# A change to a kernel

A Trainium2 kernel in raw Bass. Each change is traced through the code before it is run; then its result is given, and at the end why.

## The inputs

The reference program's inputs, by name, type and shape:

~~~text
L0_attn_x: float32 [2, 2048, 256]
L0_attn_means: float32 [8, 256]
L0_attn_prompt_weight: float32 [16, 256]
L0_attn_x_proj_weight: float32 [64, 256]
L0_attn_dt_projs_weight: float32 [256, 32]
L0_attn_dt_projs_bias: float32 [256]
L0_attn_A_logs: float32 [256, 16]
L0_attn_Ds: float32 [256]
L0_ffn_w_gate: float32 [256, 8]
L0_ffn_w1: float32 [8, 256, 512]
L0_ffn_w3: float32 [8, 256, 512]
L0_ffn_w2: float32 [8, 512, 256]
~~~

## The kernel

This version passes the check below. Parts that the changes do not touch are left out, as marked.

~~~python
from contextlib import ExitStack
import concourse.bass as bass
from concourse import mybir
F32 = mybir.dt.float32
U32 = mybir.dt.uint32
I32 = mybir.dt.int32
ALU = mybir.AluOpType
ACT = mybir.ActivationFunctionType
AX = mybir.AxisListType.X
P = 128
BATCH, LEN, D = 2, 2048, 256
TOK = BATCH * LEN
NT = TOK // P
KC = D // P
NB = 8
NS, DTR = 16, 32
NX = DTR + 2 * NS
E, H = 8, 512
HC = H // P
ROWW = D + 2
FT = (2 * TOK) // P + E - 1
FTP = FT + 1
CH = 512
NCH = TOK // CH
CPB = LEN // CH
TPC = CH // P
DG = 32
G = D // DG
NH = 4
RING = 4
# ... lines 31 to 33 left out
EPS_LN, EPS_NORM = 1e-5, 1e-12
BIG = 3.0e38
def program(nc, x_in, means_in, prompt_in, xproj_in, dtw_in, dtb_in, alog_in, ds_in, gate_in, w1_in, w3_in, w2_in, out):
    with ExitStack() as ctx:
        def sb(name, shape, dt=F32):
            return ctx.enter_context(nc.sbuf_tensor(name, shape, dt))
# ... lines 40 to 45 left out
        bc_d = dram("bc_d", [NCH, 2 * NS, CH])
        dd_d = dram("dd_d", [NCH * D, 2 * CH])
        acc_d = dram("acc_d", [TOK, D])
        y_d = dram("y_d", [TOK + P, D])
        ring = sb("ring", [P, RING, NH, CH])
        bc = sb("bc", [P, 2, 2, NH, CH])
        late = sb("late", [P, 2 * 2 * CH + 2 * TPC * D])
        dd = late[:, 0:2048].rearrange("p (s r c) -> p s r c", s=2, r=2)
        w1 = sb("w1", [P, E * KC * H])
        w3 = sb("w3", [P, E * KC * H])
        w2x = sb("w2x", [P, NT * ROWW])
        w2 = w2x[:, 0:E * HC * D]
        row = w2x[:, :].rearrange("p (t c) -> p t c", c=ROWW)
        row_u = row.bitcast(U32)
        ya = late[:, 2048:3072].rearrange("p (t c) -> p t c", t=TPC)
        yb = late[:, 3072:4096].rearrange("p (t c) -> p t c", t=TPC)
        idb = sb("idb", [P, TPC], U32)
        ids = sb("ids", [P, NT], U32)
        state = sb("state", [P, G * NH])
        keep = sb("keep", [P, NCH])
        aneg = sb("aneg", [P, G * NH])
        ident = sb("ident", [P, P])
        fold = sb("fold", [P, DG])
        y1 = sb("y1", [P, P])
        meta = sb("meta", [P, SPI, 2])
        etab = sb("etab", [1, FTP], I32)
        pool = sb("pool", [P, 5128])
        xr = pool[:, 0:512].rearrange("p (s c) -> p s c", s=2)
        xt = pool[:, 512:1024].rearrange("p (s c) -> p s c", s=2)
        sg = pool[:, 1024:2048].rearrange("p (s c) -> p s c", s=2)
        ht = pool[:, 2048:2560]
        ye = pool[:, 2560:3072].rearrange("p (s c) -> p s c", s=2)
# ... lines 78 to 84 stand in the diff
        prep = [prep_buffers(pool, late[:, 3072:3584], osort[0]),
                prep_buffers(flat, flat[:, 5128:5640], osort[1])]
        ut = [v.rearrange("p (k c) -> p k c", k=KC) for v in (pool[:, 1032:2056], flat[:, 1032:2056], flat[:, 6144:7168])]
# ... lines 88 to 94 stand in the diff
        hi_c = sb("hi_c", [NB, NCH])
        prob2 = sb("prob2", [P, NT])
        pos_a = sb("pos_a", [P, NT], U32)
        pos_1 = sb("pos_1", [P, NT], U32)
        pos_2 = sb("pos_2", [P, NT], U32)
        xin = ring[:, :, :, :].rearrange("p a b c -> p (a b c)").rearrange("p (t c) -> p t c", c=D)
        tmp = bc[:, :, :, :, :].rearrange("p a b c d -> p (a b c d)")
        room = [[tmp, 0, 2 * 2 * NH * CH], [late, 0, 4096]]
        def cut(n, parts=P):
            r = room[0] if room[0][1] + n <= room[0][2] else room[1]
            a = r[1]
            r[1] += n
            assert r[1] <= r[2]
            return r[0][0:parts, a:a + n]
        xnT = cut(2 * KC * CH).rearrange("p (s k c) -> p s k c", s=2, k=KC)
        lg = cut(NT * 16).rearrange("p (t c) -> p t c", c=16)
        pad = cut(ROWW)
# ... lines 112 to 124 stand in the diff
        km8 = cut(NB)
        mk = cut(2 * NT * NB).rearrange("p (a t k) -> p a t k", a=2, k=NB)
        o1 = cut(NT * NB).rearrange("p (t k) -> p t k", k=NB)
        o2 = cut(NT * NB).rearrange("p (t k) -> p t k", k=NB)
        sc = cut(NT * NB).rearrange("p (t k) -> p t k", k=NB)
# ... lines 130 to 158 left out
        xpnat = cut(D, NX)
        dtnat = cut(KC * DTR).rearrange("p (k r) -> p k r", k=KC)
# ... lines 161 to 165 left out
        pb = ps("pb", 1024)
        fa = [ps("fa0", 512), ps("fa1", 512)]
        fb = [ps("fb0", 512), ps("fb1", 512)]
        pz = fb[1]
        pt = ps("pt", 512)
        py = ps("py", 512)
# ... lines 172 to 182 stand in the diff
        out_ready out_put ye_put yb_put parts_in0 parts_in1 parts_in2 parts_in3 parts_in4 parts_in5 parts_in6
        parts_in7""".split()
        S = {n: sem(n) for n in names}
        x_sem = [S["x_in0"], S["x_in1"]]
# ... lines 187 to 189 left out
        def apart(eng):
            eng.sem_inc(S["passed"], 1)
# ... lines 192 to 194 left out
        def _(sp):
            x_v = x_in.rearrange("b (q j p) d -> (b q) p j d", p=P, j=TPC)
            for h in range(2):
                sp.dma_start(xin[:, TPC * h:TPC * h + TPC, :], x_v[h]).then_inc(x_sem[h], 16)
            with sp.Fori(1, NCH // 2) as i:
                for h in range(2):
                    sp.wait_ge(x_sem[h], 16 * i)
                    apart(sp)
                    sp.dma_start(xin[:, bass.ds(8 * i + 4 * h, TPC), :],
                                 x_v[bass.ds(2 * i + h, 1), :, :, :].rearrange("o p j d -> (o p) j d")).then_inc(x_sem[h], 16)
            sp.wait_ge(S["pad_ready"], 3)
            sp.dma_start(xe_d.rearrange("(t p) c -> p t c", p=P),
                         pad.rearrange("p (o c) -> p o c", o=1).to_broadcast([P, FTP, ROWW])).then_inc(S["pad_put"], 16)
            sp.dma_start(y_d[0:TOK, :].rearrange("(t p) c -> p t c", p=P),
                         pad[:, 0:D].rearrange("p (o c) -> p o c", o=1).to_broadcast([P, NT, D])).then_inc(S["pad_put"], 16)
            with sp.Fori(0, E) as e:
                for w, src in ((w1, w1_in), (w3, w3_in)):
                    sp.dma_start(w[:, bass.ds(e * (KC * H), KC * H)].rearrange("p (k h) -> p k h", k=KC),
                                 src[bass.ds(e, 1), :, :].rearrange("o (k p) h -> (o p) k h", p=P)).then_inc(S["w13_in"], 16)
            xs_v = xs_d.rearrange("(q j p) c -> q p j c", p=P, j=TPC)
            def load_sorted(c):
                sp.wait_ge(S[f"xs_put{c // CPB}"], 16 * NT // BATCH)
                if c >= 2:
                    sp.wait_ge(S["pr_tr"], c - 1)
                    sp.wait_ge(S["pr_ids"], c - 1)
                sp.dma_start(prep[c % 2]["xsr"], xs_v[c]).then_inc(S[f"xs_in{c % 2}"], 16)
            load_sorted(0)
            acc_v = acc_d.rearrange("(q j p) d -> q p j d", p=P, j=TPC)
            for q in range(NCH):
                sp.wait_ge(S["acc_ready"], q + 2)
                sp.dma_start(acc_v[q], xin[:, TPC * q:TPC * q + TPC, :]).then_inc(S["acc_put"], 16)
            def store_dd(c):
                for h in range(KC):
# ... lines 228 to 233 stand in the diff
                    apart(sp)
                    sp.wait_ge(S["dbu_done"], 2 * (unit_index(c, g) - 1))
                apart(sp)
                for q in range(P // DG):
                    sp.dma_start(dd[DG * q:DG * q + DG, g % 2, :, :].rearrange("p k c -> p (k c)"),
                                 dd_d[bass.ds(unit_index(c, g) * DG, DG), :]).then_inc(dd_in[g % 2], 16)
            def load_bc(c, parity, quarters=range(P // DG)):
                for q in quarters:
                    for r in range(2):
                        n = r * NS + NH * q
                        src = bc_d[bass.ds(c, 1), n:n + NH, :].rearrange("o n c -> o (n c)").to_broadcast([DG, NH * CH])
                        sp.dma_start(bc[DG * q:DG * q + DG, parity, r, :, :] if isinstance(parity, int) else
                                     bc[DG * q:DG * q + DG, bass.ds(parity, 1), r, :, :], src).then_inc(S["bc_in"], 16)
            def load_w2():
                for e in range(E):
                    sp.dma_start(w2[:, e * HC * D:(e + 1) * HC * D].rearrange("p (k d) -> p k d", k=HC),
                                 w2_in[e].rearrange("(k p) d -> p k d", p=P)).then_inc(S["w2_in"], 16)
            sp.wait_ge(S["acc_put"], 16 * NCH)
            load_sorted(1)
            xe_v = xe_d.rearrange("(t p) c -> t p c", p=P)
            def load_tile(j, parity, slot):
                v = xe_v[bass.ds(j, 1), :, :].rearrange("o p c -> (o p) c")
# ... lines 256 to 261 stand in the diff
                if c == NCH - 2:
                    sp.wait_ge(S["pr_tr"], NCH - 1)
                    sp.wait_ge(S["pr_ids"], NCH - 1)
                    sp.wait_ge(S["xe_put1"], 16 * NT)
                    sp.wait_ge(S["xe_put2"], 16 * NT)
# ... lines 267 to 275 stand in the diff
                        sp.wait_ge(S[f"dd_put0{h}"], 16)
                    load_dd(0, 0)
                    load_dd(0, 1)
# ... lines 279 to 285 stand in the diff
                        load_dd(c, s)
                    if s == 3:
                        if not isinstance(c, int):
                            sp.wait_ge(S["hc_done"], G * c)
                            apart(sp)
                        sp.wait_ge(S["bc_in"], 128 * (c + 1))
                        if not isinstance(c, int):
                            apart(sp)
                    j = SPI * c + 1 + s
                    sp.wait_ge(S["xtr_done"], j)
                    if not isinstance(c, int):
                        apart(sp)
                    load_tile(j + 1, s % 2, (s + 2) % SPI)
                    if 3 <= s < 3 + P // DG:
                        load_bc((c + 1) % NCH, (c + 1) % 2, [s - 3])
            turn(0)
            with sp.Fori(1, NCH) as c:
                turn(c)
# ... lines 304 to 307 left out
            parts = [slice(TPC * D * q, TPC * D * q + TPC * D) for q in range(NCH)]
# ... lines 309 to 325 left out
        def _(po):
            po.memset(ident[:, :], 0.0).then_inc(S["pool_step"], 1)
# ... lines 328 to 330 left out
            po.affine_select(out=ident[:, :], in_=ident[:, :], compare_op=ALU.not_equal, fill=1.0, base=0,
                             pattern=[[-1, P]], channel_multiplier=1).then_inc(S["pool_const"], 1)
            for q in range(P // DG):
                po.affine_select(out=fold[:, :], in_=fold[:, :], compare_op=ALU.not_equal, fill=1.0, base=-DG * q,
                                 pattern=[[-1, DG]], channel_multiplier=1).then_inc(S["pool_step"], 1)
                po.wait_ge(S["pool_step"], 4 + q)
            po.affine_select(out=tri, in_=tri, compare_op=ALU.is_gt, fill=0.0, base=0,
                             pattern=[[1, P]], channel_multiplier=-1).then_inc(S["pool_const"], 1)
            po.iota(row_u.bitcast(I32)[:, :, D:D + 1], [[P, NT], [0, 1]], base=0, channel_multiplier=1).then_inc(S["pool_const"], 1)
            po.iota(pad.bitcast(I32)[:, D:D + 1], [[0, 1]], base=TOK, channel_multiplier=1).then_inc(S["pad_ready"], 1)
            po.iota(km8, [[1, NB]], base=-NB, channel_multiplier=0, allow_small_or_imprecise_dtypes=True).then_inc(S["pool_const"], 1)
            po.iota(jt, [[1, FTP]], base=0, channel_multiplier=0, allow_small_or_imprecise_dtypes=True).then_inc(S["pool_const"], 1)
            po.iota(c512, [[CH, NCH]], base=0, channel_multiplier=0, allow_small_or_imprecise_dtypes=True).then_inc(S["pool_const"], 1)
            po.iota(iota512[:, :], [[1, CH]], base=0, channel_multiplier=0, allow_small_or_imprecise_dtypes=True).then_inc(S["pool_const"], 1)
# ... lines 345 to 355 stand in the diff
            po.wait_ge(S["ffn_pos_ready"], 1)
            po.wait_ge(S["probs_ready"], 2)
            po.wait_ge(S["pad_put"], 32)
            for t in range(NT):
# ... lines 360 to 363 left out
            po.tensor_copy(row[:, :, D + 1], prob2[:, :]).then_inc(S["pool_const"], 1)
            po.wait_ge(S["pool_const"], 8)
            for t in range(NT):
                scatter(xe_d, pos_2, t, S["xe_put2"])
            def add_expert(j, slot, parity):
                po.wait_ge(S["ye_done"], j + 2)
                if not isinstance(j, int):
                    apart(po)
                po.wait_ge(S["ye_put"], 16 * (j + 1))
                apart(po)
                po.indirect_dma_start(y_d[:, :], bass.IndirectOffsetOnAxis(ap=meta.bitcast(U32)[:, slot, 0:1], axis=0),
                                      ye[:, parity, :], None, compute_op=ALU.add).then_inc(S["ye_put"], 16)
            def add_scan(c, n):
                po.wait_ge(S["yb_done"], c + 1)
                apart(po)
                po.indirect_dma_start(acc_d[:, :], bass.IndirectOffsetOnAxis(ap=idb[:, n:n + 1], axis=0), yb[:, n, :], None,
                                      compute_op=ALU.add).then_inc(S["yb_put"], 16)
            po.wait_ge(S["acc_put"], 16 * NCH)
            po.wait_ge(S["yb_put"], 16)
            def turn(c):
                for s in range(SPI):
# ... lines 385 to 387 left out
                    else:
                        apart(po)
                        c_rows = bc[:, bass.ds(c % 2, 1), 1, :, :].rearrange("p o n c -> p (o n c)")
                    r = ring[:, s % RING, :, :].rearrange("p n c -> p (n c)")
                    po.tensor_tensor(r, r, c_rows, ALU.mult).then_inc(S["hc_done"], 1)
# ... lines 393 to 395 left out
            turn(0)
            with po.Fori(1, NCH) as c:
                turn(c)
# ... lines 399 to 407 left out
        def _(ac):
            n_const = 0
            for dst, src in ((mnat, means_in), (pnat, prompt_in), (xpnat, xproj_in),
                             (dtnat, dtw_in.rearrange("(k p) r -> p k r", p=P)),
                             *((dtb[:, k:k + 1], dtb_in[P * k:P * k + P].rearrange("(p o) -> p o", o=1)) for k in range(KC)),
                             (wg[:, :, NB:2 * NB], gate_in.rearrange("(k p) e -> p k e", p=P)),
                             (dsb, ds_in.rearrange("(o d) -> o d", o=1).to_broadcast([P, D]))):
                ac.dma_start(dst, src).then_inc(S["const_in"], 16)
                n_const += 16
            for q in range(P // DG):
                ac.dma_start(aneg[DG * q:DG * q + DG, :].rearrange("p (g n) -> p g n", g=G),
                             alog_in.rearrange("(g d) (q n) -> q d g n", d=DG, n=NH)[q]).then_inc(S["const_in"], 16)
                n_const += 16
            assert n_const == 16 * CONST_LOADS
            ac.wait_ge(S["const_in"], n_const)
            ac.wait_ge(S["norm_sq"], 1)
            ac.activation(mrec, msum, ACT.Sqrt).then_inc(S["norm_sqrt"], 1)
            ac.wait_ge(S["small_tr"], 1)
            ac.copy(xprojT[:, :, :].rearrange("p k c -> p (k c)"), pt[:, 0:128]).then_inc(S["small_cp"], 1)
# ... lines 427 to 445 stand in the diff
            ac.activation(pr, pr, ACT.Exp).then_inc(S["exp_gap"], 1)
            ac.activation(aneg[:, :], aneg[:, :], ACT.Exp).then_inc(S["aneg_exp"], 1)
            def take_u(c):
                ac.wait_ge(S["pr_tr"], c + 1)
                if c >= 3:
                    ac.wait_ge(S["pr_x"], c - 2)
                    ac.wait_ge(S["pr_du"], KC * (c - 2))
                for k in range(KC):
                    ac.copy(ut[c % 3][:, k, :], rows_ps[c % 2][k]).then_inc(S["pr_ut"], 1)
            def take_x(c):
# ... lines 456 to 469 stand in the diff
            def softplus_exp(c):
                for h in range(KC):
                    e = prep[c % 2]["el"][h]
                    ac.wait_ge(S["pr_ab"], KC * c + h + 1)
                    ac.activation(e, e, ACT.Exp, scale=-1.0).then_inc(S["pr_ex"], 1)
            def softplus_ln(c):
                for h in range(KC):
                    e = prep[c % 2]["el"][h]
                    ac.wait_ge(S["pr_ex"], KC * c + h + 1)
                    ac.activation(e, e, ACT.Ln, bias=1.0).then_inc(S["pr_ln"], 1)
            def exps(c, g):
# ... lines 481 to 487 left out
                for n in range(NH):
                    ins = ac.activation(ring[:, g % RING, n, :], dd[:, g % 2, 0, :], ACT.Exp,
                                        scale=aneg[:, NH * g + n:NH * g + n + 1])
                ins.then_inc(S["exp_done"], 1)
            def take_y(c, g, last=False):
# ... lines 493 to 498 left out
                ac.copy(ya[:, :, DG * g:DG * g + DG], pz[:, 384:512].rearrange("p (j d) -> p j d", j=TPC)).then_inc(S["ya_done"], 1)
            def hand_over(c):
                ac.wait_ge(S["ya_done"], G * (c + 1))
                ac.wait_ge(S["yb_put"], 64 * c + 16)
                ac.copy(idb[:, :], ids[:, c * TPC:c * TPC + TPC] if isinstance(c, int) else ids[:, bass.ds(c * TPC, TPC)]).then_inc(S["idb_done"], 1)
                ac.wait_ge(S["idb_done"], c + 1)
                ac.copy(yb[:, :, :].rearrange("p t c -> p (t c)"), ya[:, :, :].rearrange("p t c -> p (t c)")).then_inc(S["yb_done"], 1)
            def take_sum(c, g):
# ... lines 507 to 510 left out
                ac.copy(y1[:, :], pz[:, 256:384]).then_inc(S["y1_done"], 1)
# ... lines 512 to 522 left out
            def evac_xt(j, parity):
                ac.wait_ge(S["xtr_done"], j + 1)
                ac.copy(xt[:, parity, :], pt[:, 0:D]).then_inc(S["xt_done"], 1)
            def tanh(j, parity):
                ac.wait_ge(S["a_done"], j + 1)
                ac.activation(sg[:, parity, :], fa[parity][:, :], ACT.Tanh, scale=0.5).then_inc(S["tanh_done"], 1)
            def evac_ht(j):
                ac.wait_ge(S["htr_done"], j + 1)
                ac.copy(ht, pt[:, :]).then_inc(S["ht_done"], 1)
            def evac_y(j, parity, slot):
                ac.wait_ge(S["w2_done"], j + 1)
                if not isinstance(j, int) or j >= 2:
# ... lines 535 to 541 stand in the diff
            evac_xt(1, 1)
            def take_units(c, k):
                if k >= 3:
                    take_y(c, k - 3)
                elif not (isinstance(c, int) and c == 0):
# ... lines 547 to 552 left out
            def turn(c):
# ... lines 554 to 564 left out
            turn(0)
            with ac.Fori(1, NCH) as c:
                turn(c)
# ... lines 568 to 579 left out
            evac_y(FT - 1, (FT - 1) % 2, (FT - 1) % SPI)
        @block.vector
        def _(ve):
            chained = [0]
            def link(ins, base=0):
# ... lines 585 to 590 stand in the diff
            ve.memset(ones, 1.0)
            ve.memset(state[:, :], 0.0)
            ve.memset(cpT[:, :], 0.0)
            link(ve.memset(keep[:, :], 1.0))
            ve.memset(keep[:, CPB:CPB + 1], 0.0).then_inc(S["dve_const"], 1)
            ve.wait_ge(S["const_in"], 16 * CONST_LOADS)
            ve.tensor_tensor_reduce(mjunk, mnat, mnat, 1.0, 0.0, ALU.mult, ALU.add, msum).then_inc(S["norm_sq"], 1)
            ve.wait_ge(S["norm_sqrt"], 1)
            link(ve.tensor_scalar(mrec, mrec, EPS_NORM, None, ALU.max))
# ... lines 600 to 635 stand in the diff
            def over_t(v):
                return v.rearrange("p (o k) -> p o k", o=1).to_broadcast([P, NT, NB])
            def first_largest(src, top, onehot):
                link(ve.tensor_reduce(top, src, AX, ALU.max))
                link(ve.tensor_tensor(eq, src, over_k(top), ALU.is_equal))
# ... lines 641 to 649 stand in the diff
            link(ve.reciprocal(rn, rn))
            link(ve.tensor_tensor(sc, lg[:, :, 0:NB], over_k(rn), ALU.mult))
            first_largest(sc, mx, mk[:, 0, :, :])
            ve.engine_nop().then_inc(S["masks_ready"], 1)
            first_largest(lg[:, :, NB:2 * NB], m1, o1)
            link(ve.scalar_tensor_tensor(l2, o1, -BIG, lg[:, :, NB:2 * NB], ALU.mult, ALU.add))
# ... lines 656 to 660 left out
            def running_sum(a):
                link(ve.tensor_tensor_scan(cs[:, a:a + half], ones[:, 0:half], cn[:, a:a + half], 0.0, ALU.mult, ALU.add))
                link(ve.tensor_tensor(ex[:, a:a + half], cs[:, a:a + half], cn[:, a:a + half], ALU.subtract))
            ve.wait_ge(S["ranks_ready"], 1)
            link(ve.tensor_copy(tiles_last(cn, 0), pb[:, half:2 * half].rearrange("p (b i k) -> p b k i", **by_i)))
            running_sum(0)
            link(ve.tensor_tensor(adr[:, 0, :, :].rearrange("p (b i) k -> p b i k", b=BATCH),
                                  pb[:, 0:half].rearrange("p (b i k) -> p b i k", **by_i),
                                  ex[:, 0:half].rearrange("p (b k i) -> p b i k", **by_i), ALU.add))
            link(ve.tensor_tensor(adr[:, 0, :, :], adr[:, 0, :, :], mk[:, 0, :, :], ALU.mult))
            link(ve.tensor_reduce(posf, adr[:, 0, :, :], AX, ALU.add))
            ve.tensor_copy(pos_a[:, :], posf).then_inc(S["pos_ready"], 1)
            first_largest(l2, m2, o2)
            ve.tensor_tensor(pr, m2, m1, ALU.subtract).then_inc(S["gap_ready"], 1)
            link(ve.tensor_tensor(mk[:, 1, :, :], o1, o2, ALU.add))
            ve.engine_nop().then_inc(S["masks_ready"], 1)
            ve.wait_ge(S["exp_gap"], 1)
            link(ve.tensor_scalar(mx, pr, 1.0, None, ALU.add))
            link(ve.reciprocal(mx, mx))
            ve.tensor_copy(row[:, :, D + 1], mx).then_inc(S["probs_ready"], 1)
            ve.tensor_tensor(prob2[:, :], pr, mx, ALU.mult).then_inc(S["probs_ready"], 1)
            ve.wait_ge(S["ranks_ready"], 2)
            link(ve.tensor_copy(tiles_last(cn, 1), pb[:, 3 * half:4 * half].rearrange("p (i k) -> p k i", k=NB)))
            running_sum(half)
            start = tiles_last(ex, 1)[:, :, 0]
            link(ve.tensor_tensor(tl, tiles_last(cs, 1)[:, :, NT - 1], start, ALU.subtract))
            link(ve.tensor_scalar(tli.bitcast(I32), tl, float(P - 1), None, ALU.add))
            link(ve.tensor_scalar(tli.bitcast(I32), tli.bitcast(I32), P.bit_length() - 1, None, ALU.arith_shift_right))
            link(ve.tensor_copy(tl, tli.bitcast(I32)))
            link(ve.tensor_tensor_scan(ct, ones[:, 0:NB], tl, 0.0, ALU.mult, ALU.add))
# ... lines 691 to 713 left out
            def cluster_rows(c):
                if c >= 2:
                    ve.wait_ge(S["pr_x"], c - 1)
                if c:
                    ve.wait_ge(S["pr_os"], c)
                osort = prep[c % 2]["osort"]
                link(ve.tensor_scalar(over, iota512[:, :], hi_c[:, c:c + 1], None, ALU.is_ge))
                ve.scalar_tensor_tensor(osort, iota512[:, :], lo_c[:, c:c + 1], over, ALU.is_ge, ALU.subtract).then_inc(S["pr_os"], 1)
# ... lines 722 to 724 left out
            with ve.Fori(0, NCH) as q:
                x_q = xin[:, bass.ds(TPC * q, TPC), :]
                ve.wait_ge(S["acc_ready"], q + 1)
                link(ve.tensor_tensor(skip, row[:, bass.ds(TPC * q, TPC), 0:D],
                                      dsb.rearrange("p (o d) -> p o d", o=1).to_broadcast([P, TPC, D]), ALU.mult), q)
                ve.tensor_tensor(x_q, x_q, skip, ALU.add).then_inc(S["acc_ready"], 1)
            assert chained[0] - before_acc == 1
            chained[0] = before_acc + NCH
            ve.wait_ge(S["acc_ready"], NCH + 1)
            ve.wait_ge(S["aneg_exp"], 1)
            ve.tensor_scalar(aneg[:, :], aneg[:, :], -1.0, None, ALU.mult).then_inc(S["aneg_exp"], 1)
            def take_ids(c):
                ve.wait_ge(S[f"xs_in{c % 2}"], 16 * (c // 2 + 1))
                ve.tensor_copy(ids[:, TPC * c:TPC * c + TPC], prep[c % 2]["xsr"].bitcast(U32)[:, :, D]).then_inc(S["pr_ids"], 1)
            def prepare(c):
                buf = prep[c % 2]
                if c + 1 < NCH:
                    take_ids(c + 1)
                for h in range(KC):
                    ve.wait_ge(S["pr_ab"], KC * c + h + 1)
                    if c >= 2:
                        ve.wait_ge(S[f"dd_put{c % 2}{h}"], 16 * (c // 2))
                    ve.tensor_scalar(buf["dd"][h][:, 0, :], delta_ps[h][:, :], dtb[:, h:h + 1], 0.0, ALU.add,
                                     ALU.max).then_inc(S["pr_re"], 1)
                if c + 2 < NCH:
                    cluster_rows(c + 2)
                for h in range(KC):
                    n = KC * c + h
                    delta, du = buf["dd"][h][:, 0, :], buf["dd"][h][:, 1, :]
                    ve.wait_ge(S["pr_ln"], n + 1)
                    ve.wait_ge(S["pr_re"], n + 1)
                    ve.tensor_tensor(delta, delta, buf["el"][h], ALU.add).then_inc(S["pr_de"], 1)
                    ve.wait_ge(S["pr_de"], n + 1)
                    ve.wait_ge(S["pr_ut"], KC * (c + 1))
                    ve.tensor_tensor(du, delta, ut[c % 3][:, h, :], ALU.mult).then_inc(S["pr_du"], 1)
            def unit(c, g, parity):
                u = unit_index(c, g)
                ve.wait_ge(dd_in[g % 2], 64 * (c * (G // 2) + g // 2 + 1))
                for half2 in range(2):
# ... lines 764 to 767 left out
                    ve.tensor_tensor(pb[:, :].rearrange("p (n c) -> p n c", n=2),
                                     dd[:, g % 2, 1, :].rearrange("p (o c) -> p o c", o=1).to_broadcast([P, 2, CH]),
                                     b_rows, ALU.mult).then_inc(S["dbu_done"], 1)
# ... lines 771 to 773 left out
                    for m in range(2):
                        n = 2 * half2 + m
                        r = ring[:, g % RING, n, :]
                        ve.tensor_tensor_scan(r, r, pb[:, CH * m:CH * m + CH], state[:, NH * g + n:NH * g + n + 1],
                                              ALU.mult, ALU.add).then_inc(S["scan_done"], 1)
                ve.wait_ge(S["scan_done"], 4 * u + 4)
                ve.tensor_copy(state[:, NH * g:NH * g + NH], ring[:, g % RING, :, CH - 1]).then_inc(S["h_ready"], 1)
# ... lines 781 to 783 left out
            def silu(j, parity):
                ve.wait_ge(S["tanh_done"], j + 1)
                s = sg[:, parity, :]
                ve.scalar_tensor_tensor(s, s, 1.0, fa[parity][:, :], ALU.add, ALU.mult).then_inc(S["s1_done"], 1)
                ve.wait_ge(S["s1_done"], j + 1)
                ve.wait_ge(S["b_done"], j + 1)
                ve.scalar_tensor_tensor(s, s, 0.5, fb[0][:, :], ALU.mult, ALU.mult).then_inc(S["silu_done"], 1)
            silu(0, 0)
            def turn(c):
                if not isinstance(c, int):
                    ve.wait_ge(S["h_ready"], G * c)
                    ve.tensor_scalar(state[:, :], state[:, :], keep[:, bass.ds(c, 1)], None, ALU.mult).then_inc(S["keep_done"], 1)
# ... lines 796 to 800 left out
            turn(0)
            with ve.Fori(1, NCH) as c:
                turn(c)
            for j in REST:
                silu(j, j % 2)
            for q in range(NCH):
                a, b = [w[:, TPC * D * q:TPC * D * q + TPC * D] for w in (w1, flat)]
                ve.wait_ge(S[f"parts_in{q}"], 32)
                ve.tensor_tensor(a, a, b, ALU.add).then_inc(S["out_ready"], 1)
        @block.tensor
        def _(pe):
            pe.wait_ge(S["const_in"], 16 * CONST_LOADS)
            pe.wait_ge(S["pool_const"], 1)
            pe.wait_ge(S["norm_ready"], 1)
            for k in range(KC):
                cols = slice(P * k, P * k + P)
                pe.transpose(pt[:, NX * k:NX * k + NX], xpnat[:, cols], ident[0:NX, 0:NX])
# ... lines 818 to 826 stand in the diff
            pe.wait_ge(S["cp_ready"], 1)
            def turn_tokens(q):
                h = q % 2
# ... lines 830 to 850 stand in the diff
                masks = mk[:, kind, :, :].rearrange("p t k -> p (t k)")
                pe.matmul(pb[:, 512 * kind:512 * kind + 256], tri, masks, start=True, stop=True)
                pe.matmul(pb[:, 512 * kind + 256:512 * kind + 512], ones[:, 0:P], masks, start=True,
                          stop=True).then_inc(S["ranks_ready"], 1)
            def turn_rows(c):
                pe.wait_ge(S[f"xs_in{c % 2}"], 16 * (c // 2 + 1))
                if c == 0:
                    pe.wait_ge(S["ln_ev"], 2 * NCH)
                elif c == 1:
                    pe.wait_ge(S["ffn_pos_ready"], 1)
                else:
                    pe.wait_ge(S["pr_ut"], KC * (c - 1))
                for t in range(TPC):
                    for k in range(KC):
                        ins = pe.transpose(rows_ps[c % 2][k][:, P * t:P * t + P], prep[c % 2]["xsr"][:, t, P * k:P * k + P],
                                           ident[:, :])
                ins.then_inc(S["pr_tr"], 1)
            def project(c):
                buf = prep[c % 2]
                pe.wait_ge(S["pr_ut"], KC * (c + 1))
# ... lines 871 to 888 stand in the diff
                if not (isinstance(c, int) and c == 0 and g == 0):
                    pe.wait_ge(S["y1_done"], u)
                for n in range(NH):
                    for q in range(TPC):
                        ins = pe.matmul(pz[DG * q:DG * q + DG, 256:384], fold[:, :], ring[:, g % RING, n, P * q:P * q + P],
                                        start=(n == 0), stop=(n == NH - 1), tile_position=(0, DG * q))
                ins.then_inc(S["sum_done"], 1)
            def turn_y(c, g):
# ... lines 897 to 900 left out
                pe.transpose(pz[:, 384:512], y1[:, :], ident[:, :]).then_inc(S["ytr_done"], 1)
# ... lines 902 to 909 left out
            def turn_x(j, parity, landed):
                pe.wait_ge(xr_in[parity], landed)
                for k in range(KC):
                    ins = pe.transpose(pt[:, P * k:P * k + P], xr[:, parity, P * k:P * k + P], ident[:, :])
                ins.then_inc(S["xtr_done"], 1)
            def expert_of(j):
                apart(pe)
                return pe.value_load(etab[0:1, bass.ds(j, 1)], min_val=0, max_val=E - 1)
            def up(j, parity, e):
                pe.wait_ge(S["xt_done"], j + 1)
                for w, dst, done in ((w1, fa[parity], S["a_done"]), (w3, fb[0], S["b_done"])):
                    if w is w3 and not (isinstance(j, int) and j == 0):
                        pe.wait_ge(S["silu_done"], j)
                    for k in range(KC):
                        ins = pe.matmul(dst[:, :], xt[:, parity, P * k:P * k + P],
                                        w[:, bass.ds(e * (KC * H) + H * k, H)], start=(k == 0), stop=(k == KC - 1))
                    ins.then_inc(done, 1)
            def turn_h(j, parity):
                pe.wait_ge(S["silu_done"], j + 1)
                for k in range(HC):
                    ins = pe.transpose(pt[:, P * k:P * k + P], sg[:, parity, P * k:P * k + P], ident[:, :])
                ins.then_inc(S["htr_done"], 1)
            def down(j, e):
                pe.wait_ge(S["ht_done"], j + 1)
                for k in range(HC):
                    ins = pe.matmul(py[:, 0:D], ht[:, P * k:P * k + P],
                                    w2[:, bass.ds(e * (HC * D) + D * k, D)], start=(k == 0), stop=(k == HC - 1))
                ins.then_inc(S["w2_done"], 1)
            pe.wait_ge(S["pr_de"], KC * NCH)
            pe.wait_ge(S["pr_xd"], NCH)
            pe.wait_ge(S["w13_in"], 16 * 2 * E)
# ... lines 941 to 943 left out
            pe.wait_ge(S["w2_in"], 16 * E)
# ... lines 945 to 954 left out
            def turn(c):
# ... lines 956 to 1008 left out
~~~

## The check

Each version is built for the chip and then run in the instruction-level simulator with its race detector on. The run must end, and the outputs must be finite and agree with the reference within bounds. A version can fail by a data race, a semaphore race, a deadlock, NaN or inf, wrong values, a read of memory that it has not written, or a refusal by the build. The simulator fills memory that was never written with NaN and refuses most reads of bytes that still belong to an earlier tile.

## Change 1, to the kernel above

~~~diff
--- before.py
+++ after.py
@@ -78,7 +78,7 @@
         flat = ring[:, :, :, :].rearrange("p a b c -> p (a b c)")
         def prep_buffers(v, el1, osort):
             return dict(xsr=v[:, 0:TPC * (D + 1)].rearrange("p (t c) -> p t c", c=D + 1),
-                        xd=v[:, 2056:2568], el=[v[:, 2568:3080], el1],
+                        xd=v[:, 2056:2056 + CH // 2], el=[v[:, 2568:3080], el1],
                         dd=[v[:, 3080 + 1024 * h:4104 + 1024 * h].rearrange("p (k c) -> p k c", k=2) for h in range(KC)],
                         osort=osort)
         osort = [sb("osort0", [NB, CH])[:, :], sb("osort1", [NB, CH])[:, :]]
@@ -88,7 +88,7 @@
         over = late[0:NB, 3584:4096]
         iota512 = sb("iota512", [NB, CH])
         xprojT = sb("xprojT", [P, KC, NX])
-        dtwT = sb("dtwT", [DTR, D])
+        dtwT = sb("dtwT", [P, D])
         dtb = sb("dtb", [P, KC])
         cpT = sb("cpT", [NB, NX])
         lo_c = sb("lo_c", [NB, NCH])
@@ -112,13 +112,15 @@
         dsb = cut(D)
         ones = cut(2 * NB * NT)
         tri = cut(P)
-        wg = cut(KC * 16).rearrange("p (k c) -> p k c", k=KC)
+        wg = cut(KC * DG).rearrange("p (k c) -> p k c", k=KC)
+        lgT = cut(P)
         nat = cut(D * 3 + 64)
-        stats = cut(TPC * 6).rearrange("p (t c) -> p t c", c=6)
-        mv = cut(TPC * 2).rearrange("p (t c) -> p t c", c=2)
-        sd = cut(TPC)
-        rs = cut(TPC)
-        rt = cut(TPC)
+        stats = cut(2 * TPC * 6).rearrange("p (t c) -> p t c", c=6)
+        mv = cut(2 * TPC * 2).rearrange("p (t c) -> p t c", c=2)
+        sd = cut(2 * TPC)
+        rs = cut(2 * TPC)
+        rt = cut(2 * TPC)
+        mean = cut(NT)
         var = cut(NT)
         rstd = cut(NT)
         rn = cut(NT)
@@ -172,11 +174,11 @@
         rows_ps = [(fa[0][:, :], fb[0][:, :]), (pb[:, 0:512], pb[:, 512:1024])]
         x_ps = [fa[1], py]
         delta_ps = [fb[1], pt]
-        names = """passed x_in0 x_in1 const_in pad_ready pad_put w13_in w2_in ln_stats ln_sd ln_rows ln_tr ln_ev
-        ln_mm acc_ready acc_put pool_const dve_const small_tr small_cp cp_ready norm_sq norm_sqrt
+        names = """passed x_in0 x_in1 const_in pad_ready pad_put w13_in w2_in ln_stats ln_var ln_sd ln_rows0 ln_rows1 ln_tr ln_ev
+        ln_mm ln_lgt ln_back acc_ready acc_put pool_const dve_const small_tr small_cp cp_ready norm_sq norm_sqrt
         norm_ready sqrt_v sqrt_done chain masks_ready ranks_ready gap_ready exp_gap probs_ready pos_ready
         ffn_pos_ready pool_step xs_put0 xs_put1 xe_put1 xe_put2 aneg_exp
-        xs_in0 xs_in1 pr_tr pr_ut pr_os pr_x pr_xd pr_dp pr_ab pr_ex pr_ln pr_de pr_du bc_put0 bc_put1 dd_put00 dd_put01 dd_put10 dd_put11 pr_ids pr_re
+        xs_in0 xs_in1 pr_tr pr_ut pr_os pr_x pr_xd pr_dp0 pr_dp1 pr_dh0 pr_dh1 pr_ab pr_ex pr_ln pr_de pr_du bc_put0 bc_put1 dd_put00 dd_put01 dd_put10 dd_put11 pr_ids pr_re
         bc_in dd_in0 dd_in1 exp_done dbu_done scan_done keep_done h_ready hc_done sum_done y1_done ytr_done
         ya_done yb_done idb_done
         xr_in0 xr_in1 xtr_done xt_done a_done b_done tanh_done s1_done silu_done htr_done ht_done w2_done ye_done
@@ -228,6 +230,11 @@
                     sp.wait_ge(S["pr_du"], KC * c + h + 1)
                     sp.dma_start(dd_d[D * c + P * h:D * c + P * h + P, :],
                                  prep[c % 2]["dd"][h].rearrange("p k c -> p (k c)")).then_inc(S[f"dd_put{c % 2}{h}"], 16)
+            def store_bc(c):
+                sp.wait_ge(S["pr_xd"], c + 1)
+                for n in range(2):
+                    sp.dma_start(bc_d[c][:, CH // 2 * n:CH // 2 * n + CH // 2],
+                                 prep[c % 2]["xd"][NX * n + DTR:NX * n + NX, :]).then_inc(S[f"bc_put{c % 2}"], 16)
             def load_dd(c, g):
                 if not (isinstance(c, int) and c == 0 and g < 2):
                     sp.wait_ge(S["exp_done"], unit_index(c, g) - 1)
@@ -256,6 +263,7 @@
                 sp.dma_start(xr[:, parity, :], v[:, 0:D]).then_inc(xr_in[parity], 16)
                 sp.dma_start(meta[:, slot, :], v[:, D:ROWW]).then_inc(xr_in[parity], 16)
             load_sorted(2)
+            store_bc(0)
             for c in range(NCH):
                 if c + 3 < NCH:
                     load_sorted(c + 3)
@@ -267,9 +275,11 @@
                     load_tile(0, 0, 0)
                     load_tile(1, 1, 1)
                     load_w2()
+                if c + 1 < NCH:
+                    store_bc(c + 1)
                 store_dd(c)
                 if c == 2:
-                    sp.wait_ge(S["bc_put0"], 16)
+                    sp.wait_ge(S["bc_put0"], 32)
                     load_bc(0, 0)
                 if c == 3:
                     for h in range(KC):
@@ -279,7 +289,7 @@
             for n in range(KC * 2):
                 sp.wait_ge(S[f"dd_put{n // 2}{n % 2}"], 16 * NCH // 2)
             for n in range(2):
-                sp.wait_ge(S[f"bc_put{n}"], 16 * NCH // 2)
+                sp.wait_ge(S[f"bc_put{n}"], 32 * NCH // 2)
             def turn(c):
                 for s in range(SPI):
                     if not (isinstance(c, int) and s < 2):
@@ -345,11 +355,17 @@
             def scatter(dst, index, t, done):
                 po.indirect_dma_start(dst[:, :], bass.IndirectOffsetOnAxis(ap=index[:, t:t + 1], axis=0),
                                       row[:, t, 0:dst.shape[1]], None).then_inc(done, 16)
+            for i in range(NCH // 2):
+                po.wait_ge(S["ln_stats"], i + 1)
+                for t in range(2 * TPC * i + TPC, 2 * TPC * (i + 1)):
+                    po.tensor_scalar(row[:, t, 0:D], xin[:, t, :], mean[:, t:t + 1], rstd[:, t:t + 1], ALU.subtract,
+                                     ALU.mult).then_inc(S["ln_rows1"], 1)
+            po.wait_ge(S["ln_rows1"], NT // 2)
             po.wait_ge(S["pad_ready"], 3)
             for at, name in ((0, "yb_put"), (P // 2, "ye_put")):
                 po.dma_start(y_d[TOK + at:TOK + at + P // 2, :], pad[at:at + P // 2, 0:D]).then_inc(S[name], 16)
             po.wait_ge(S["pos_ready"], 1)
-            po.wait_ge(S["ln_rows"], NT)
+            po.wait_ge(S["ln_rows0"], NT // 2)
             po.wait_ge(S["pool_const"], 3)
             for t in range(NT):
                 scatter(xs_d, pos_a, t, S[f"xs_put{t // (NT // BATCH)}"])
@@ -427,19 +443,25 @@
             ac.copy(wg[:, :, 0:NB], pt[:, 128:144].rearrange("p (k r) -> p k r", k=KC)).then_inc(S["small_cp"], 1)
             ac.copy(mT, pt[:, 144:160].rearrange("p (k r) -> p k r", k=KC)).then_inc(S["small_cp"], 1)
             ac.copy(pT, pt[:, 160:192].rearrange("p (k r) -> p k r", k=KC)).then_inc(S["small_cp"], 1)
-            ac.copy(dtwT[:, :], pt[0:DTR, 192:448]).then_inc(S["small_cp"], 1)
+            for at in (0, NX):
+                ac.copy(dtwT[at:at + DTR, :], pt[at:at + DTR, 192:448]).then_inc(S["small_cp"], 1)
             ac.wait_ge(S["ln_mm"], 2)
             ac.wait_ge(S["dve_const"], 1)
             ac.copy(cpT[:, DTR + NS:NX], py[0:NB, 0:NS]).then_inc(S["cp_ready"], 1)
-            with ac.Fori(0, NCH // 2) as i:
-                for h in range(2):
-                    q = 2 * i + h
-                    ac.wait_ge(S["ln_stats"], q + 1)
-                    ac.activation(sd, rt, ACT.Sqrt).then_inc(S["ln_sd"], 1)
-                    ac.wait_ge(S["ln_tr"], q + 1)
+            def deviation(i):
+                ac.wait_ge(S["ln_var"], i + 1)
+                ac.activation(sd, rt, ACT.Sqrt).then_inc(S["ln_sd"], 1)
+            deviation(0)
+            for q in range(NCH):
+                ac.wait_ge(S["ln_tr"], q + 1)
+                if q >= 2:
                     ac.wait_ge(S["ln_mm"], q + 1)
-                    for k, src in enumerate((fa[h], fb[h])):
-                        ac.copy(xnT[:, h, k, :], src[:, :]).then_inc(S["ln_ev"], 1)
+                for k, src in enumerate((fa[q % 2], fb[q % 2])):
+                    ac.copy(xnT[:, q % 2, k, :], src[:, :]).then_inc(S["ln_ev"], 1)
+                ac.wait_ge(S["ln_mm"], q + 3)
+                ac.copy(lgT, pt[:, 0:P]).then_inc(S["ln_lgt"], 1)
+                if q % 2 == 0 and q + 2 < NCH:
+                    deviation(q // 2 + 1)
             ac.wait_ge(S["sqrt_v"], 1)
             ac.activation(rn, var, ACT.Sqrt, scale=float(D)).then_inc(S["sqrt_done"], 1)
             ac.wait_ge(S["gap_ready"], 1)
@@ -456,14 +478,13 @@
                 xd = prep[c % 2]["xd"]
                 ac.wait_ge(S["pr_x"], c + 1)
                 if c >= 2:
-                    ac.wait_ge(S[f"bc_put{c % 2}"], 16 * (c // 2))
-                    ac.wait_ge(S["pr_dp"], KC * (c - 1))
-                ac.copy(xd[0:NX, :], x_ps[c % 2][0:NX, :]).then_inc(S["pr_xd"], 1)
-                ac.wait_ge(S["pr_xd"], c + 1)
-                ac.dma_start(bc_d[c], xd[DTR:NX, :]).then_inc(S[f"bc_put{c % 2}"], 16)
+                    ac.wait_ge(S[f"bc_put{c % 2}"], 32 * (c // 2))
+                    for h in range(KC):
+                        ac.wait_ge(S[f"pr_dp{h}"], c - 1)
+                ac.copy(xd, x_ps[c % 2][:, 0:CH // 2]).then_inc(S["pr_xd"], 1)
             def softplus_abs(c):
                 for h in range(KC):
-                    ac.wait_ge(S["pr_dp"], KC * c + h + 1)
+                    ac.wait_ge(S[f"pr_dp{h}"], c + 1)
                     if c >= 2:
                         ac.wait_ge(S["pr_de"], KC * (c - 2) + h + 1)
                     ac.activation(prep[c % 2]["el"][h], delta_ps[h][:, :], ACT.Abs, bias=dtb[:, h:h + 1]).then_inc(S["pr_ab"], 1)
@@ -535,7 +556,7 @@
                     ac.wait_ge(S["ye_put"], 16 * j)
                 ac.activation(ye[:, parity, :], py[:, 0:D], ACT.Copy, scale=meta[:, slot, 1:2]).then_inc(S["ye_done"], 1)
             for n in range(2):
-                ac.wait_ge(S[f"bc_put{n}"], 16 * NCH // 2)
+                ac.wait_ge(S[f"bc_put{n}"], 32 * NCH // 2)
             ac.sem_inc(S["ye_done"], 1)
             evac_xt(0, 0)
             tanh(0, 0)
@@ -585,6 +606,7 @@
                 chained[0] += 1
                 ins.then_inc(S["chain"], 1)
                 ve.wait_ge(S["chain"], base + chained[0])
+            ve.memset(wg[:, :, 2 * NB:DG], 0.0)
             ve.memset(pad[:, 0:D], 0.0).then_inc(S["pad_ready"], 1)
             ve.sem_inc(S["acc_ready"], 1)
             ve.memset(pad[:, D + 1:ROWW], 0.0).then_inc(S["pad_ready"], 1)
@@ -600,36 +622,38 @@
             link(ve.reciprocal(mrec, mrec))
             ve.tensor_scalar(mnrm, mnat, mrec, None, ALU.mult).then_inc(S["norm_ready"], 1)
             before_ln = chained[0]
-            LN_LINKS = 16
+            LN_LINKS = 7
             with ve.Fori(0, NCH // 2) as i:
                 base = i * LN_LINKS
+                q8 = 2 * TPC * i
                 for h in range(2):
-                    q4 = 8 * i + 4 * h
-                    x_t = [xin[:, bass.ds(q4 + t, 1), :].rearrange("p o d -> p (o d)") for t in range(TPC)]
                     ve.wait_ge(x_sem[h], 16 * (i + 1))
-                    for t in range(TPC):
-                        ins = ve.bn_stats(stats[:, t, :], x_t[t])
-                    link(ins, base)
-                    apart(ve)
-                    for t in range(TPC):
-                        ins = ve.bn_aggr(mv[:, t, :], stats[:, t, :])
-                    link(ins, base)
-                    ve.tensor_copy(var[:, bass.ds(q4, TPC)], mv[:, :, 1])
-                    ve.tensor_scalar(rt, mv[:, :, 1], EPS_LN, None, ALU.add).then_inc(S["ln_stats"], 1)
-                    ve.wait_ge(S["ln_stats"], 2 * i + h + 1)
-                    ve.wait_ge(S["ln_sd"], 2 * i + h + 1)
-                    link(ve.reciprocal(rs, sd), base)
-                    link(ve.tensor_tensor(sd, rs, rs, ALU.mult), base)
-                    link(ve.tensor_tensor(sd, sd, rt, ALU.mult), base)
-                    link(ve.tensor_scalar(sd, sd, -0.5, 1.5, ALU.mult, ALU.add), base)
-                    link(ve.tensor_tensor(rs, rs, sd, ALU.mult), base)
-                    link(ve.tensor_copy(rstd[:, bass.ds(q4, TPC)], rs), base)
-                    for t in range(TPC):
-                        ve.tensor_scalar(row[:, bass.ds(q4 + t, 1), 0:D].rearrange("p o d -> p (o d)"), x_t[t],
-                                         mv[:, t, 0:1], rs[:, t:t + 1], ALU.subtract, ALU.mult).then_inc(S["ln_rows"], 1)
+                    for t in range(TPC * h, TPC * h + TPC):
+                        ins = ve.bn_stats(stats[:, t, :], xin[:, bass.ds(q8 + t, 1), :].rearrange("p o d -> p (o d)"))
+                link(ins, base)
+                apart(ve)
+                for t in range(2 * TPC):
+                    ins = ve.bn_aggr(mv[:, t, :], stats[:, t, :])
+                link(ins, base)
+                ve.tensor_copy(var[:, bass.ds(q8, 2 * TPC)], mv[:, :, 1])
+                ve.tensor_copy(mean[:, bass.ds(q8, 2 * TPC)], mv[:, :, 0])
+                ve.tensor_scalar(rt, mv[:, :, 1], EPS_LN, None, ALU.add).then_inc(S["ln_var"], 1)
+                ve.wait_ge(S["ln_var"], i + 1)
+                ve.wait_ge(S["ln_sd"], i + 1)
+                link(ve.reciprocal(rs, sd), base)
+                link(ve.tensor_tensor(sd, rs, rs, ALU.mult), base)
+                link(ve.tensor_tensor(sd, sd, rt, ALU.mult), base)
+                link(ve.tensor_scalar(sd, sd, -0.5, 1.5, ALU.mult, ALU.add), base)
+                link(ve.tensor_tensor(rs, rs, sd, ALU.mult), base)
+                ve.tensor_copy(rstd[:, bass.ds(q8, 2 * TPC)], rs).then_inc(S["ln_stats"], 1)
+                for t in range(TPC):
+                    ve.tensor_scalar(row[:, bass.ds(q8 + t, 1), 0:D].rearrange("p o d -> p (o d)"),
+                                     xin[:, bass.ds(q8 + t, 1), :].rearrange("p o d -> p (o d)"),
+                                     mv[:, t, 0:1], rs[:, t:t + 1], ALU.subtract, ALU.mult).then_inc(S["ln_rows0"], 1)
             assert chained[0] - before_ln == LN_LINKS
             chained[0] = before_ln + LN_LINKS * (NCH // 2)
-            ve.wait_ge(S["ln_rows"], NT)
+            ve.wait_ge(S["ln_rows0"], NT // 2)
+            ve.wait_ge(S["ln_rows1"], NT // 2)
             ve.engine_nop().then_inc(S["sqrt_v"], 1)
             def over_k(v):
                 return v.rearrange("p (t o) -> p t o", o=1).to_broadcast([P, NT, NB])
@@ -641,9 +665,9 @@
                 link(ve.tensor_tensor(eq, eq, over_t(km8), ALU.mult))
                 link(ve.tensor_reduce(mn8, eq, AX, ALU.min))
                 link(ve.tensor_tensor(onehot, over_t(km8), over_k(mn8), ALU.is_equal))
-            ve.wait_ge(S["ln_mm"], NCH + 2)
+            ve.wait_ge(S["ln_back"], 1)
             ve.wait_ge(S["pool_const"], 7)
-            link(ve.tensor_copy(lg.rearrange("p t c -> p (t c)"), py[:, :]))
+            link(ve.tensor_copy(lg, pb[:, :].rearrange("p (t c) -> p t c", c=DG)[:, :, 0:2 * NB]))
             ve.wait_ge(S["sqrt_done"], 1)
             link(ve.tensor_tensor(rn, rn, rstd, ALU.mult))
             link(ve.tensor_scalar(rn, rn, EPS_NORM, None, ALU.max))
@@ -818,9 +842,11 @@
                 pe.transpose(pt[:, 128 + NB * k:136 + NB * k], mnrm[:, cols], ident[0:NB, 0:NB])
                 pe.transpose(pt[:, 144 + NB * k:152 + NB * k], mnat[:, cols], ident[0:NB, 0:NB])
                 pe.transpose(pt[:, 160 + NS * k:176 + NS * k], pnat[:, cols], ident[0:NS, 0:NS])
-                ins = pe.transpose(pt[0:DTR, 192 + P * k:192 + P * k + P], dtnat[:, k, :], ident[:, :])
+                for at in (0, NX):
+                    ins = pe.matmul(pt[at:at + DTR, 192 + P * k:192 + P * k + P], dtnat[:, k, :], ident[:, :], start=True,
+                                    stop=True, tile_position=(0, at))
             ins.then_inc(S["small_tr"], 1)
-            pe.wait_ge(S["small_cp"], 5)
+            pe.wait_ge(S["small_cp"], 6)
             for k in range(KC):
                 ins = pe.matmul(py[0:NB, 0:NS], mT[:, k, :], pT[:, k, :], start=(k == 0), stop=(k == KC - 1))
             ins.then_inc(S["ln_mm"], 2)
@@ -830,21 +856,26 @@
                 if q > 1:
                     pe.wait_ge(S["ln_ev"], 2 * (q - 1))
                 for t in range(TPC):
-                    pe.wait_ge(S["ln_rows"], TPC * q + t + 1)
+                    pe.wait_ge(S[f"ln_rows{h}"], TPC * (q // 2) + t + 1)
                     for k, dst in enumerate((fa[h], fb[h])):
                         ins = pe.transpose(dst[:, P * t:P * t + P], row[:, TPC * q + t, P * k:P * k + P], ident[:, :])
                 ins.then_inc(S["ln_tr"], 1)
+            def turn_logits(q):
+                pe.wait_ge(S["ln_lgt"], q + 1)
+                return pe.transpose(pb[:, P * q:P * q + P], lgT, ident[:, :])
             turn_tokens(0)
             for q in range(NCH):
                 if q + 1 < NCH:
                     turn_tokens(q + 1)
+                if q:
+                    turn_logits(q - 1)
                 pe.wait_ge(S["ln_ev"], 2 * (q + 1))
-                for t in range(TPC):
-                    col = 16 * (TPC * q + t)
-                    for k in range(KC):
-                        ins = pe.matmul(py[:, col:col + 16], xnT[:, q % 2, k, P * t:P * t + P], wg[:, k, :],
-                                        start=(k == 0), stop=(k == KC - 1))
+                for k in range(KC):
+                    for t in range(TPC):
+                        ins = pe.matmul(pt[DG * t:DG * t + DG, 0:P], wg[:, k, :], xnT[:, q % 2, k, P * t:P * t + P],
+                                        start=(k == 0), stop=(k == KC - 1), tile_position=(0, DG * t))
                 ins.then_inc(S["ln_mm"], 1)
+            turn_logits(NCH - 1).then_inc(S["ln_back"], 1)
             pe.wait_ge(S["pool_const"], 2)
             for kind in range(2):
                 pe.wait_ge(S["masks_ready"], kind + 1)
@@ -871,18 +902,26 @@
                 pe.wait_ge(S["pr_os"], c + 1)
                 if c >= 2:
                     pe.wait_ge(S["pr_xd"], c - 1)
-                x_out = x_ps[c % 2][0:NX, :]
-                for k in range(KC):
-                    pe.matmul(x_out, xprojT[:, k, :], ut[c % 3][:, k, :], start=(k == 0), stop=False)
-                pe.matmul(x_out, cpT[:, :], buf["osort"], start=False, stop=True).then_inc(S["pr_x"], 1)
+                halves = [(slice(NX * n, NX * n + NX), slice(CH // 2 * n, CH // 2 * n + CH // 2)) for n in range(2)]
+                for k in range(KC + 1):
+                    lhs, rhs = (xprojT[:, k, :], ut[c % 3][:, k, :]) if k < KC else (cpT[:, :], buf["osort"])
+                    for to, tokens in halves:
+                        ins = pe.matmul(x_ps[c % 2][to, 0:CH // 2], lhs, rhs[:, tokens], start=(k == 0), stop=(k == KC),
+                                        tile_position=(0, to.start))
+                ins.then_inc(S["pr_x"], 1)
             def project_delta(c):
                 pe.wait_ge(S["pr_xd"], c + 1)
-                for h in range(KC):
-                    if c:
-                        pe.wait_ge(S["pr_re"], KC * (c - 1) + h + 1)
-                    dst = delta_ps[h]
-                    pe.matmul(dst[:, :], dtwT[:, P * h:P * h + P], prep[c % 2]["xd"][0:DTR, :], start=True,
-                              stop=True).then_inc(S["pr_dp"], 1)
+                for turn, done in ((0, "pr_dh"), (1, "pr_dp")):
+                    for h in range(KC):
+                        n = (h + turn) % 2
+                        at = NX * n
+                        if turn == 0 and c:
+                            pe.wait_ge(S["pr_re"], KC * (c - 1) + h + 1)
+                        if turn == 1:
+                            pe.wait_ge(S[f"pr_dh{h}"], c + 1)
+                        pe.matmul(delta_ps[h][:, CH // 2 * n:CH // 2 * n + CH // 2], dtwT[at:at + DTR, P * h:P * h + P],
+                                  prep[c % 2]["xd"][at:at + DTR, :], start=True, stop=True,
+                                  tile_position=(at, 0)).then_inc(S[f"{done}{h}"], 1)
             def fold_states(c, g):
                 u = unit_index(c, g)
                 pe.wait_ge(S["hc_done"], u + 1)
~~~

### Trace

1. The hunks in order.
- `xd` narrows to 256 columns; `dtwT` grows to [128, 256].
- `wg` widens to [128, 2, 32]; `lgT` and `mean` are new; `stats`, `mv`, `sd`, `rs`, `rt` double.
- New semaphores: `ln_var`, `ln_rows0/1`, `ln_lgt`, `ln_back`, `pr_dp0/1`, `pr_dh0/1`.
- SP: `store_bc` writes `bc_d` in two DMAs; `bc_put` counts double.
- Pool: normalises the odd chunks from `mean` and `rstd`.
- ScalarE: two `dtwT` copies, `deviation`, the `lgT` copy from `pt`, `take_x` without its DMA.
- VectorE: memset of `wg[:, :, 16:32]`, statistics over 8 tiles, `lg` read from `pb`.
- TensorE: `dtnat` by matmul at partitions 0 and 64, logits column-tiled into `pt`, `turn_logits` into `pb`, tiled `project` and `project_delta`.

2. Space in `cut`. Printed cuts in elements: `xnT` 2048, `lg` 512, `pad` 258, `dsb` 256, `ones` 512, `tri` 128, `wg` 64, `lgT` 128, `nat` 832, `stats` 48, `mv` 16, 3 × 8, 4 × 32, `km8` 8, `mk` 512, `o1`/`o2`/`sc` 768: 6242 of 8192, with `late` as a second room. Growth is about 236 elements. Lines 130 to 158 are left out, so the total cannot be formed.

3. Statistics chain. Trip i: `link` is called after `bn_stats`, after `bn_aggr` and five times in the Newton step, 7 = `LN_LINKS`. ScalarE reads `rt` after `ln_var >= i+1`; VectorE reads `sd` after `ln_sd >= i+1`. Does `deviation(i+1)` overwrite `sd` while trip i uses it? It waits `ln_var >= i+2`, raised in trip i+1 behind linked instructions. The row ops read `mv` and `rs`, both behind `link`. `bn_aggr` of the next trip rewrites `mv` only after the linked `bn_stats`, which sit behind the row ops in the FIFO queue. Sound.

4. Pool normalisation. For i = 0, t = 4..7; for i = 3, t = 28..31. It waits `ln_stats >= i+1`, raised by the `rstd` copy; the `mean` copy is earlier on VectorE, ahead of the instruction whose `ln_var` VectorE itself awaited, and the `x_sem` waits precede both. Operands are SBUF only, both pointer scalars fp32. The Pool iota writes column D of `row`, disjoint from 0:D. `xin` is overwritten by the `acc` loop only after VectorE's `ln_rows1 >= 16`. TensorE waits `ln_rows{h} >= 4*(q//2)+t+1`: q = 3, t = 3 gives `ln_rows1 >= 8`, tile 15. Correct.

5. Cycle search. ScalarE trip q waits `ln_tr >= q+1`, then `ln_mm >= q+3`. TensorE trip q runs `turn_tokens(q+1)` first. For q = 1 that needs `ln_rows0 >= 5`, thus `ln_sd >= 2`, which `deviation(1)` gives at the end of ScalarE trip 0, after `ln_mm >= 3` from TensorE trip 0. TensorE trip 0 needs `ln_rows1 >= 4` (Pool, `ln_stats >= 1`) and `ln_ev >= 2`. For q = 5, `turn_tokens(6)` needs `deviation(3)` from ScalarE trip 4. `ln_mm` ends at 2 + 8 = 10 = 7 + 3. The iotas before the Pool loop print no wait on later work. No cycle arises.

6. Logits in `pt`. Are `pt[:, 0:128]` writes safe against the earlier small copies? TensorE waited `small_cp >= 6`: xprojT, wg, mT, pT and two `dtwT` copies make 6. Against the `lgT` read of trip q−1? `turn_logits(q-1)` waits `ln_lgt >= q` before the matmuls. Does the `lgT` copy of trip q overwrite what `turn_logits(q-1)` reads? It waits `ln_mm >= q+3`, carried by a matmul issued after that transpose; the Trainium skill, "TensorE: Matmul & The Clock Gate", has matmuls, transposes included, finishing in program order. The four groups sit in quadrants 0 to 3, so each `start` clears only its own bits. `wg[:, :, 16:32]` is zeroed before the instruction raising `dve_const`; ScalarE waits for that before `cp_ready`, which TensorE awaits. Written before read.

7. Layout of `lg`. `pt[32t+r, tok]` transposes to `pb[tok, 128q+32t+r]`; the view with c = 32 gives tile 4q+t, columns 0:16. All 1024 columns are written before `ln_back`. The rank matmuls into `pb` wait `masks_ready`, raised after the linked `lg` copy. Indices agree.

8. `dtwT` and `project`. The matmul with lhsT `dtnat[:, k, :]` [128, 32] and `ident` gives the transpose at partitions 0:32 and 64:96; exactly those are copied and later read. `project` writes partitions 0:64 and 64:128, columns 0:256, separate quadrants, all written. For k = 2 the operands have 8 partitions at row 0, the same row origin. `xd` then holds tokens 0:256 on top and 256:512 below; `store_bc` takes rows 32:64 and 96:128 into the matching token columns.

9. `project_delta`. Turn 0: h = 0 uses row tile 0 into `fb[1]` columns 0:256; h = 1 uses row tile 64 into `pt` columns 256:512. Turn 1 swaps the row tiles. The Trainium skill, "PSUM — Partial Sum Buffer", forbids different row tiles writing one bank together; `pe.wait_ge(S[f"pr_dh{h}"], c + 1)` separates the two writers of each bank. Neighbours in issue order go to different banks. For c+1, `pr_re >= 2c+h+1` follows `pr_ab`, which follows `pr_dp{h} >= c+1`. A second `start=True` clears bits, not data. `take_x` waits both `pr_dp{h} >= c-1`, covering all four reads of `xd` by chunk c−2.

10. Semaphore `bc_put`. Two DMAs of 16 per chunk; every wait is a multiple of 32. SP waits `bc_put0 >= 32` at c = 2. By then SP has issued `store_bc(0)` before the loop, `store_bc(2)` at c = 1 and `store_bc(3)` at c = 2. Could chunk 2's increments meet that wait? `store_bc(2)` waits `pr_xd >= 3`, and `take_x(2)` waits `bc_put0 >= 32` first, so the first 32 come from chunk 0 alone. `take_x(4)` waits 64; `store_bc(4)` lies behind it. Finals are 128 = 32 × 8 / 2. Unambiguous.

11. SP order. `store_bc(0)` follows `load_sorted(2)` and needs chunk 0 only. At trip c, `load_sorted(c+3)` needs `pr_tr` and `pr_ids >= c+2`; `store_bc(c+1)` needs `take_x(c+1)`, which needs `store_bc(c-1)`, already issued; `store_dd(c)` follows. `take_x(c+1)` needs `cluster_rows(c+1)` from `prepare(c-1)`, which needs `store_dd(c-3)`. The ScalarE and TensorE call order (lines 512 to 522, 902 to 909) is left out; the printed lines form no cycle.

12. Removed waits. `ln_mm >= NCH + 2` is replaced by `ln_back`, later still. `project_delta(0)` reuses `pt` and `project(1)` reuses `py` far behind `ln_lgt >= 8` and `cp_ready`.

13. Weighing. No fault follows from the printed lines. The riskiest new access is the pair of row-tiled writes into each `delta_ps` bank, closed by the `pr_dh{h}` wait; next is the `mean` read on Pool, closed by `ln_stats`. The forecast is a pass.

Verdict before the run: it passes the check (chance of passing: 66 in 100).

### Result

The version passed the check.

## Why change 1 passed

A near version failed with a data race:

~~~text
PsumBankConflict: PSUM bank conflict (core 0): PE WRITE(fb1) and the earlier PE WRITE(fb1) both use PSUM bank 5, partitions 0-31, and nothing orders them: the earlier instruction is PE instruction #169 and engine PE is only synchronized with PE instructions through #168. PSUM collision: two Tensor Engine matmuls from different row tiles (stationary operands at SBUF partitions 0 and 64, tiling mode 32x128) write the same PSUM bank quadrant (partitions 0-127 and 0-127) without ordering. The PE array runs different row tiles of one tiling mode concurrently; on trn2 this is NRT error 1004 (PSUM_COLLISION) at 4 or more fp32 columns per matmul and silently wrong sums at 1-2 columns.
[cut]
~~~

From that version to this one (the hunks that bear on the fault; one other is left out):

~~~diff
--- before.py
+++ after.py
@@ -179,5 +179,5 @@
         norm_ready sqrt_v sqrt_done chain masks_ready ranks_ready gap_ready exp_gap probs_ready pos_ready
         ffn_pos_ready pool_step xs_put0 xs_put1 xe_put1 xe_put2 aneg_exp
-        xs_in0 xs_in1 pr_tr pr_ut pr_os pr_x pr_xd pr_dp pr_ab pr_ex pr_ln pr_de pr_du bc_put0 bc_put1 dd_put00 dd_put01 dd_put10 dd_put11 pr_ids pr_re
+        xs_in0 xs_in1 pr_tr pr_ut pr_os pr_x pr_xd pr_dp0 pr_dp1 pr_dh0 pr_dh1 pr_ab pr_ex pr_ln pr_de pr_du bc_put0 bc_put1 dd_put00 dd_put01 dd_put10 dd_put11 pr_ids pr_re
         bc_in dd_in0 dd_in1 exp_done dbu_done scan_done keep_done h_ready hc_done sum_done y1_done ytr_done
         ya_done yb_done idb_done
@@ -911,13 +912,15 @@
             def project_delta(c):
                 pe.wait_ge(S["pr_xd"], c + 1)
-                for h in range(KC):
-                    if c:
-                        pe.wait_ge(S["pr_re"], KC * (c - 1) + h + 1)
-                    dst = delta_ps[h]
-                    for n in range(2):
+                for turn, done in ((0, "pr_dh"), (1, "pr_dp")):
+                    for h in range(KC):
+                        n = (h + turn) % 2
                         at = NX * n
-                        ins = pe.matmul(dst[:, CH // 2 * n:CH // 2 * n + CH // 2], dtwT[at:at + DTR, P * h:P * h + P],
-                                        prep[c % 2]["xd"][at:at + DTR, :], start=True, stop=True, tile_position=(at, 0))
-                    ins.then_inc(S["pr_dp"], 1)
+                        if turn == 0 and c:
+                            pe.wait_ge(S["pr_re"], KC * (c - 1) + h + 1)
+                        if turn == 1:
+                            pe.wait_ge(S[f"pr_dh{h}"], c + 1)
+                        pe.matmul(delta_ps[h][:, CH // 2 * n:CH // 2 * n + CH // 2], dtwT[at:at + DTR, P * h:P * h + P],
+                                  prep[c % 2]["xd"][at:at + DTR, :], start=True, stop=True,
+                                  tile_position=(at, 0)).then_inc(S[f"{done}{h}"], 1)
             def fold_states(c, g):
                 u = unit_index(c, g)
~~~

The riskiest place is `project_delta`. Each `delta_ps[h]` bank receives two matmuls from different row tiles, `tile_position=(at, 0)` with `at` equal to 0 and 64.

The rule stands in the Trainium skill, "PSUM — Partial Sum Buffer": different row tiles may not write one bank at once, and software has to keep them apart. The message states the same rule. Program order only fixes the order in which matmuls start and finish; row tiles still overlap in time.

The near version issued both row tiles back to back in `for n in range(2)`, into the same `dst`, with no wait. The message names `fb1`, bank 5, and stationary operands at partitions 0 and 64. These are the two `dtwT[at:at + DTR, ...]` matmuls for h = 0: `delta_ps[0]` is `fb[1]`, and their stationary operands of 32 partitions by 128 columns match the message's tiling mode 32x128. Their columns, 0:256 and 256:512, are disjoint, which does not help inside one bank.

This version still writes `fb[1]` from both row tiles. The first writer increments `pr_dh{h}` on completion, and the second stands behind `pe.wait_ge(S[f"pr_dh{h}"], c + 1)`. The matmuls that may overlap go to `fb[1]` and `pt`, two banks. The next chunk's first write waits for `pr_re`, which follows `pr_ab` and so `pr_dp{h}`. On a chip: not run.

The trace in hindsight. Step 9 decided it: it named the two row-tiled writers of each `delta_ps` bank and the `pr_dh{h}` wait, whose absence fails the near version.

Step 2 is false in one number: "Printed cuts in elements ... 6242" omits the printed `xpnat` (256) and `dtnat` (64); the sum is 6562.

Steps 2 and 11 rested on left-out lines, the remaining `cut` calls and the ScalarE and TensorE call order. The pass settles both for this build and simulator run: the space fits and no cycle forms.

To carry over. When a change splits a matmul into row tiles with `tile_position`, list the PSUM bank that each tile writes. Two row tiles of one tiling mode writing one PSUM bank and quadrant need a completion wait or an explicit drain between them, even on disjoint columns.
